# Tensor-engine instruction order inside the pipelined step of the GAT edge stage

A Trainium2 kernel in raw Bass, reviewed for correctness before it was run.

## The reference

~~~python
import numpy as np
import jax
import jax.numpy as jnp
def _softmax(x, axis=-1):
    return jax.nn.softmax(x, axis=axis)
def _gelu(x):
    return jax.nn.gelu(x, approximate=True)
def _silu(x):
    return jax.nn.silu(x)
def _sigmoid(x):
    return jax.nn.sigmoid(x)
def _layernorm(x, axis=-1, eps=1e-05):
    m = jnp.mean(x, axis=axis, keepdims=True)
    v = jnp.var(x, axis=axis, keepdims=True)
    return (x - m) / jnp.sqrt(v + eps)
def _scatter_add(tgt, idx, src, axis=0):
    return tgt.at[idx].add(src)
def _segment_sum(src, seg, n):
    return jax.ops.segment_sum(src, seg, n)
kernel_name = 'mk_gnn_preln_d2_gnn_r8_4a5d30'
def setup_inputs(seed: int=0):
    np.random.seed(seed)
    _w = jnp.asarray
    def _rec_inputs():
        import jax
        import jax.numpy as jnp
        _gk = jax.random.key(seed)
        x = -0.000202 + 1 * jax.random.normal(jax.random.fold_in(_gk, 1), (6250, 256), jnp.float32)
        _s = jax.random.randint(jax.random.fold_in(_gk, 2), (50000,), 0, 6250, jnp.int32)
        _d = jax.random.randint(jax.random.fold_in(_gk, 3), (50000,), 0, 6250, jnp.int32)
        _loop = jnp.arange(6250, dtype=jnp.int32)
        src = jnp.concatenate([_s, _d, _loop])
        dst = jnp.concatenate([_d, _s, _loop])
        _o = jnp.argsort(dst, stable=True)
        src = src[_o]
        dst = dst[_o]
        edge_attr_4 = 0.00121237 + 1.00026 * jax.random.normal(jax.random.fold_in(_gk, 12), (106250, 4), jnp.float32)
        edge_attr_8 = jax.random.uniform(jax.random.fold_in(_gk, 13), (106250, 8), jnp.float32, 0.0, 1)
        node_vec1 = jax.random.uniform(jax.random.fold_in(_gk, 14), (6250, 1), jnp.float32, 0.0, 1)
        return (x, src, dst, edge_attr_4, edge_attr_8, node_vec1)
    x, src, dst, edge_attr_4, edge_attr_8, node_vec1 = _rec_inputs()
    def _L0_gnn_setup():
        import jax, jax.numpy as jnp
        import numpy as np
        N = 3125
        E = 50000
        MUL = 64
        NB = 8
        RN = 64
        NUM_NEIGH = 16.0
        INV_SQRT3 = 1.0 / np.sqrt(3.0)
        def _forward(node_input, node_attr, edge_attr, edge_length_embedded, W_sc0, W_sc1, W_lin1_0, W_lin1_1, fc_w0, fc_w1, W_lin2_0, W_lin2_1, edge_src, edge_dst):
            Nn = node_input.shape[0]
            z = node_attr
            x0 = node_input[:, :MUL]
            x1 = node_input[:, MUL:].reshape(Nn, MUL, 3)
            inv_m = 1.0 / np.sqrt(MUL)
            s0 = x0 @ W_sc0 * z * inv_m
            s1 = jnp.einsum('nuc,uv->nvc', x1, W_sc1) * z[:, :, None] * inv_m
            h0 = x0 @ W_lin1_0 * z * inv_m
            h1 = jnp.einsum('nuc,uv->nvc', x1, W_lin1_1) * z[:, :, None] * inv_m
            hid = jax.nn.silu(edge_length_embedded @ fc_w0 / np.sqrt(NB))
            w = hid @ fc_w1 / np.sqrt(RN)
            wA, wB, wC, wD = (w[:, :MUL], w[:, MUL:2 * MUL], w[:, 2 * MUL:3 * MUL], w[:, 3 * MUL:])
            xs0 = h0[edge_src]
            xs1 = h1[edge_src]
            sh0 = edge_attr[:, :1]
            sh1 = edge_attr[:, 1:4]
            midA = wA * xs0 * sh0
            midD = wD * jnp.einsum('euc,ec->eu', xs1, sh1) * INV_SQRT3
            midB = (wB * xs0)[:, :, None] * sh1[:, None, :]
            midC = wC[:, :, None] * xs1 * sh0[:, None, :]
            mid0 = jnp.concatenate([midA, midD], axis=1)
            mid1 = jnp.concatenate([midB, midC], axis=1)
            inv_nb = 1.0 / np.sqrt(NUM_NEIGH)
            y0 = jax.ops.segment_sum(mid0, edge_dst, num_segments=Nn) * inv_nb
            y1 = jax.ops.segment_sum(mid1.reshape(mid1.shape[0], -1), edge_dst, num_segments=Nn).reshape(Nn, 2 * MUL, 3) * inv_nb
            inv_2m = 1.0 / np.sqrt(2 * MUL)
            o0 = y0 @ W_lin2_0 * z * inv_2m
            o1 = jnp.einsum('nuc,uv->nvc', y1, W_lin2_1) * z[:, :, None] * inv_2m
            c_s = np.float32(np.sin(np.pi / 8.0))
            c_x = np.float32(np.cos(np.pi / 8.0))
            out0 = c_s * s0 + c_x * o0
            out1 = c_s * s1 + c_x * o1
            return jnp.concatenate([out0, out1.reshape(Nn, 3 * MUL)], axis=1)
        key = jax.random.key(seed)
        ks = jax.random.split(key, 14)
        f32 = jnp.float32
        return {'node_input': jax.random.normal(ks[0], (N, 4 * MUL), f32), 'node_attr': jnp.ones((N, 1), f32), 'edge_src': jax.random.randint(ks[1], (E,), 0, N, dtype=jnp.int32), 'edge_dst': jax.random.randint(ks[2], (E,), 0, N, dtype=jnp.int32), 'edge_attr': jax.random.normal(ks[3], (E, 4), f32), 'edge_length_embedded': jax.random.uniform(ks[4], (E, NB), f32), 'W_sc0': jax.random.normal(ks[5], (MUL, MUL), f32), 'W_sc1': jax.random.normal(ks[6], (MUL, MUL), f32), 'W_lin1_0': jax.random.normal(ks[7], (MUL, MUL), f32), 'W_lin1_1': jax.random.normal(ks[8], (MUL, MUL), f32), 'fc_w0': jax.random.normal(ks[9], (NB, RN), f32), 'fc_w1': jax.random.normal(ks[10], (RN, 4 * MUL), f32), 'W_lin2_0': jax.random.normal(ks[11], (2 * MUL, MUL), f32), 'W_lin2_1': jax.random.normal(ks[12], (2 * MUL, MUL), f32)}
    _L0_gnn_all = _L0_gnn_setup()
    _L0_gnn_in = {k: v for k, v in _L0_gnn_all.items() if k in ('W_sc0', 'W_sc1', 'W_lin1_0', 'W_lin1_1', 'fc_w0', 'fc_w1', 'W_lin2_0', 'W_lin2_1')}
    del _L0_gnn_all
    def _L1_gnn_setup():
        import jax, jax.numpy as jnp
        import numpy as np
        N_NODES = 1250
        N_EDGES = 40000
        FEA = 256
        HID = 256
        HEADS = 4
        ODIM = HID // HEADS
        NEG_SLOPE = 0.2
        def _gat_layer(x, W, al, ar, b, src, dst):
            n = x.shape[0]
            z = (x @ W).reshape(n, HEADS, ODIM)
            el = jnp.sum(z * al, axis=-1)
            er = jnp.sum(z * ar, axis=-1)
            e = jax.nn.leaky_relu(el[src] + er[dst], negative_slope=NEG_SLOPE)
            e_max = jax.ops.segment_max(e, dst, num_segments=n)
            ex = jnp.exp(e - e_max[dst])
            denom = jax.ops.segment_sum(ex, dst, num_segments=n)
            alpha = ex / denom[dst]
            msg = z[src] * alpha[:, :, None]
            out = jax.ops.segment_sum(msg, dst, num_segments=n)
            out = out + x.reshape(n, HEADS, ODIM)
            out = out + b.reshape(HEADS, ODIM)
            out = jax.nn.elu(out)
            return out.reshape(n, HID)
        key = jax.random.key(seed)
        ks = jax.random.split(key, 12)
        inp = {'features': jax.random.normal(ks[0], (N_NODES, FEA), dtype=jnp.float32), 'src': jax.random.randint(ks[1], (N_EDGES,), 0, N_NODES, dtype=jnp.int32), 'dst': jax.random.randint(ks[2], (N_EDGES,), 0, N_NODES, dtype=jnp.int32), 'W0': jax.random.normal(ks[3], (FEA, HID), dtype=jnp.float32) * (1.0 / np.sqrt(FEA)), 'al0': jax.random.normal(ks[4], (HEADS, ODIM), dtype=jnp.float32) * 0.1, 'ar0': jax.random.normal(ks[5], (HEADS, ODIM), dtype=jnp.float32) * 0.1, 'b0': jnp.zeros((HID,), dtype=jnp.float32), 'W1': jax.random.normal(ks[6], (HID, HID), dtype=jnp.float32) * (1.0 / np.sqrt(HID)), 'al1': jax.random.normal(ks[7], (HEADS, ODIM), dtype=jnp.float32) * 0.1, 'ar1': jax.random.normal(ks[8], (HEADS, ODIM), dtype=jnp.float32) * 0.1, 'b1': jnp.zeros((HID,), dtype=jnp.float32)}
        return inp
    _L1_gnn_all = _L1_gnn_setup()
    _L1_gnn_in = {k: v for k, v in _L1_gnn_all.items() if k in ('W0', 'al0', 'ar0', 'b0', 'W1', 'al1', 'ar1', 'b1')}
    del _L1_gnn_all
    return {'x': x, 'src': src, 'dst': dst, 'edge_attr_4': edge_attr_4, 'edge_attr_8': edge_attr_8, 'node_vec1': node_vec1, 'L0_gnn_W_sc0': _L0_gnn_in['W_sc0'], 'L0_gnn_W_sc1': _L0_gnn_in['W_sc1'], 'L0_gnn_W_lin1_0': _L0_gnn_in['W_lin1_0'], 'L0_gnn_W_lin1_1': _L0_gnn_in['W_lin1_1'], 'L0_gnn_fc_w0': _L0_gnn_in['fc_w0'], 'L0_gnn_fc_w1': _L0_gnn_in['fc_w1'], 'L0_gnn_W_lin2_0': _L0_gnn_in['W_lin2_0'], 'L0_gnn_W_lin2_1': _L0_gnn_in['W_lin2_1'], 'L1_gnn_W0': _L1_gnn_in['W0'], 'L1_gnn_al0': _L1_gnn_in['al0'], 'L1_gnn_ar0': _L1_gnn_in['ar0'], 'L1_gnn_b0': _L1_gnn_in['b0'], 'L1_gnn_W1': _L1_gnn_in['W1'], 'L1_gnn_al1': _L1_gnn_in['al1'], 'L1_gnn_ar1': _L1_gnn_in['ar1'], 'L1_gnn_b1': _L1_gnn_in['b1']}
def reference(x, src, dst, edge_attr_4, edge_attr_8, node_vec1, L0_gnn_W_sc0, L0_gnn_W_sc1, L0_gnn_W_lin1_0, L0_gnn_W_lin1_1, L0_gnn_fc_w0, L0_gnn_fc_w1, L0_gnn_W_lin2_0, L0_gnn_W_lin2_1, L1_gnn_W0, L1_gnn_al0, L1_gnn_ar0, L1_gnn_b0, L1_gnn_W1, L1_gnn_al1, L1_gnn_ar1, L1_gnn_b1):
    import jax
    import jax.numpy as jnp
    def _L0_gnn_ref(node_input, node_attr, edge_src, edge_dst, edge_attr, edge_length_embedded, W_sc0, W_sc1, W_lin1_0, W_lin1_1, fc_w0, fc_w1, W_lin2_0, W_lin2_1):
        import jax, jax.numpy as jnp
        import numpy as np
        N = 3125
        E = 50000
        MUL = 64
        NB = 8
        RN = 64
        NUM_NEIGH = 16.0
        INV_SQRT3 = 1.0 / np.sqrt(3.0)
        def _forward(node_input, node_attr, edge_attr, edge_length_embedded, W_sc0, W_sc1, W_lin1_0, W_lin1_1, fc_w0, fc_w1, W_lin2_0, W_lin2_1, edge_src, edge_dst):
            Nn = node_input.shape[0]
            z = node_attr
            x0 = node_input[:, :MUL]
            x1 = node_input[:, MUL:].reshape(Nn, MUL, 3)
            inv_m = 1.0 / np.sqrt(MUL)
            s0 = x0 @ W_sc0 * z * inv_m
            s1 = jnp.einsum('nuc,uv->nvc', x1, W_sc1) * z[:, :, None] * inv_m
            h0 = x0 @ W_lin1_0 * z * inv_m
            h1 = jnp.einsum('nuc,uv->nvc', x1, W_lin1_1) * z[:, :, None] * inv_m
            hid = jax.nn.silu(edge_length_embedded @ fc_w0 / np.sqrt(NB))
            w = hid @ fc_w1 / np.sqrt(RN)
            wA, wB, wC, wD = (w[:, :MUL], w[:, MUL:2 * MUL], w[:, 2 * MUL:3 * MUL], w[:, 3 * MUL:])
            xs0 = h0[edge_src]
            xs1 = h1[edge_src]
            sh0 = edge_attr[:, :1]
            sh1 = edge_attr[:, 1:4]
            midA = wA * xs0 * sh0
            midD = wD * jnp.einsum('euc,ec->eu', xs1, sh1) * INV_SQRT3
            midB = (wB * xs0)[:, :, None] * sh1[:, None, :]
            midC = wC[:, :, None] * xs1 * sh0[:, None, :]
            mid0 = jnp.concatenate([midA, midD], axis=1)
            mid1 = jnp.concatenate([midB, midC], axis=1)
            inv_nb = 1.0 / np.sqrt(NUM_NEIGH)
            y0 = jax.ops.segment_sum(mid0, edge_dst, num_segments=Nn) * inv_nb
            y1 = jax.ops.segment_sum(mid1.reshape(mid1.shape[0], -1), edge_dst, num_segments=Nn).reshape(Nn, 2 * MUL, 3) * inv_nb
            inv_2m = 1.0 / np.sqrt(2 * MUL)
            o0 = y0 @ W_lin2_0 * z * inv_2m
            o1 = jnp.einsum('nuc,uv->nvc', y1, W_lin2_1) * z[:, :, None] * inv_2m
            c_s = np.float32(np.sin(np.pi / 8.0))
            c_x = np.float32(np.cos(np.pi / 8.0))
            out0 = c_s * s0 + c_x * o0
            out1 = c_s * s1 + c_x * o1
            return jnp.concatenate([out0, out1.reshape(Nn, 3 * MUL)], axis=1)
        return _forward(node_input, node_attr, edge_attr, edge_length_embedded, W_sc0, W_sc1, W_lin1_0, W_lin1_1, fc_w0, fc_w1, W_lin2_0, W_lin2_1, edge_src, edge_dst)
    def _L1_gnn_ref(features, src, dst, W0, al0, ar0, b0, W1, al1, ar1, b1):
        import jax, jax.numpy as jnp
        import numpy as np
        N_NODES = 1250
        N_EDGES = 40000
        FEA = 256
        HID = 256
        HEADS = 4
        ODIM = HID // HEADS
        NEG_SLOPE = 0.2
        def _gat_layer(x, W, al, ar, b, src, dst):
            n = x.shape[0]
            z = (x @ W).reshape(n, HEADS, ODIM)
            el = jnp.sum(z * al, axis=-1)
            er = jnp.sum(z * ar, axis=-1)
            e = jax.nn.leaky_relu(el[src] + er[dst], negative_slope=NEG_SLOPE)
            e_max = jax.ops.segment_max(e, dst, num_segments=n)
            ex = jnp.exp(e - e_max[dst])
            denom = jax.ops.segment_sum(ex, dst, num_segments=n)
            alpha = ex / denom[dst]
            msg = z[src] * alpha[:, :, None]
            out = jax.ops.segment_sum(msg, dst, num_segments=n)
            out = out + x.reshape(n, HEADS, ODIM)
            out = out + b.reshape(HEADS, ODIM)
            out = jax.nn.elu(out)
            return out.reshape(n, HID)
        x = _gat_layer(features, W0, al0, ar0, b0, src, dst)
        x = _gat_layer(x, W1, al1, ar1, b1, src, dst)
        return x
    h = jnp.maximum(_layernorm(x, axis=-1), 0.0)
    x = x + _L0_gnn_ref(h, node_vec1, src, dst, edge_attr_4, edge_attr_8, L0_gnn_W_sc0, L0_gnn_W_sc1, L0_gnn_W_lin1_0, L0_gnn_W_lin1_1, L0_gnn_fc_w0, L0_gnn_fc_w1, L0_gnn_W_lin2_0, L0_gnn_W_lin2_1)
    h = jnp.maximum(_layernorm(x, axis=-1), 0.0)
    x = x + _L1_gnn_ref(h, src, dst, L1_gnn_W0, L1_gnn_al0, L1_gnn_ar0, L1_gnn_b0, L1_gnn_W1, L1_gnn_al1, L1_gnn_ar1, L1_gnn_b1)
    return x
_drawn_inputs = setup_inputs
def setup_inputs(seed=0):
    import zlib
    import numpy as np
    out = dict(_drawn_inputs(seed))
    spreads = {'L1_gnn_b0': (0.0, 0.1), 'L1_gnn_b1': (0.0, 0.1)}
    factors = {}
    for name, (base, spread) in spreads.items():
        noise = np.random.default_rng([zlib.crc32(name.encode()), seed]).standard_normal(out[name].shape)
        drawn = base * np.exp(spread * noise) if base else spread * noise
        out[name] = jnp.asarray(drawn.astype(out[name].dtype))
    for name, factor in factors.items():
        out[name] = (out[name] * factor).astype(out[name].dtype)
    return out
~~~

## The kernel before

This version passed the check below.

Parts that the change does not touch are left out, as marked.

~~~python
from contextlib import ExitStack
import concourse.bass as bass
from concourse import mybir
F32 = mybir.dt.float32
I32 = mybir.dt.int32
ACT = mybir.ActivationFunctionType
ALU = mybir.AluOpType
AX = mybir.AxisListType
P = 128
N = 6250
E = 106250
D = 256
MUL = 64
HEADS = 4
HF = D // HEADS
NBAS = 8
RN = 64
G = 8
GE = G * P
NG = -(-E // GE)
NTILES = NG * G
EP = NG * GE
NW = 128
NB = 4
TW = NW // NB
PB = 2 * P
NPB = 2 * -(-(N + NW) // (2 * PB))
NC = NPB * PB
NT = NC // P
SPARE = NC - NW
QV = 3
VP = -(-(NG + NC // TW + 12) // QV)
VT = QV * VP
QT = VT // 4
REAL = NPB - 1
MIN_QUADS, MAX_QUADS = -(-NG // 4), -(-(NG + N // TW) // 4)
TR = G * HEADS
LANES = HEADS * (G + 1)
SCRATCH = 9476
ZW = D + 2 * HEADS
LOW = -1.0e38
EPS = 1e-5
INV_M = MUL ** -0.5
C_S = 0.3826834261417389
C_X = 0.9238795042037964
OUT_SCALE = C_X * (2 * MUL) ** -0.5 / 4.0 * RN ** -0.5
INV_SQRT3 = 3.0 ** -0.5
NEG_SLOPE = 0.2
class Mem:
    pass
def allocate(nc, ctx, io):
# ... lines 52 to 54 left out
    def sb(name, shape, dt=F32):
        return ctx.enter_context(nc.sbuf_tensor(name, shape, dt))
    def dram(name, shape, dt=F32):
        return nc.dram_tensor(name, shape, dt, kind="Internal").ap()
# ... lines 59 to 113 left out
PAIRS = 2 * D
X_SLOTS = 8
ROW_SLOTS = 3
# ... lines 117 to 124 left out
def front_stage(nc, m):
    io = m.io
    V = nc.vector
    with ExitStack() as ctx:
        def sem(name):
            return m.sems.enter_context(nc.semaphore("fr_" + name))
        def ps(name):
            return ctx.enter_context(nc.psum_tensor("fr_" + name, [P, 512], F32))
# ... lines 133 to 193 left out
        WEIGHTS = 2 + 2 + 3 + 6 + 6
# ... lines 195 to 300 left out
        def _(pool):
# ... lines 302 to 310 left out
            def lanes():
# ... lines 312 to 326 left out
                EACH = LANES // HEADS
# ... lines 328 to 692 left out
FIRST_DONE = 3
ROWS_DONE = FIRST_DONE + 11
TABLE_DONE = ROWS_DONE + 3 + 3 + 10
FLAGS_DONE = TABLE_DONE + 2
# ... lines 697 to 702 left out
STAGED = G + NB + 1
# ... lines 704 to 724 left out
def conv_stage(nc, m):
    V = nc.vector
    UNIT = 4
    BLOCKS = 8
    with ExitStack() as ctx:
        def sem(name):
            return m.sems.enter_context(nc.semaphore("ce_" + name))
# ... lines 732 to 763 left out
        ps_w = [ctx.enter_context(nc.psum_tensor(f"ce_w{q}", [P, UNIT, 4, MUL], F32)) for q in range(2)]
        ps_hid = ctx.enter_context(nc.psum_tensor("ce_hid", [P, GE // 2], F32))
        ps_part = ctx.enter_context(nc.psum_tensor("ce_part", [P, BLOCKS * MUL], F32))
        ps_sum = ctx.enter_context(nc.psum_tensor("ce_sum", [P, 4, NW], F32))
        ps_node = ctx.enter_context(nc.psum_tensor("ce_node", [P, 512], F32))
# ... lines 769 to 930 left out
        def _(pe):
# ... lines 932 to 935 left out
            def weights(v, u, q):
# ... lines 937 to 945 left out
                ins.then_inc(w_ready, 1)
            def tile_sums(v, u, q):
                pe.wait_ge(msg_ready, v * 2 + (q + 1 + UNIT))
                if q == 0:
# ... lines 950 to 1005 left out
            def step(quad, r, ahead):
                v = quad * 4 + r
                u = r % 2
                tile_sums(v, u, 0)
                if ahead >= 1:
                    hidden(v + 1)
# ... lines 1012 to 1014 left out
                if r == 3:
                    table(quad, 1)
                tile_sums(v, u, 1)
                if ahead >= 1:
                    weights(v + 1, 1 - u, 1)
# ... lines 1020 to 1158 left out
def gat_stage(nc, m, layer):
    V = nc.vector
    with ExitStack() as ctx:
        def sem(name):
            return m.sems.enter_context(nc.semaphore(f"ge{layer}_" + name))
        def sb(name, shape, dt=F32):
            return ctx.enter_context(nc.sbuf_tensor(f"ge{layer}_" + name, shape, dt))
        def ps(name, shape):
            return ctx.enter_context(nc.psum_tensor(f"ge{layer}_" + name, shape, F32))
# ... lines 1168 to 1219 left out
        FAC = 3 * NW
# ... lines 1221 to 1228 left out
        ROWS = 2 if layer == 0 else 1
# ... lines 1230 to 1232 left out
        (sp_done, pe_go, idx_ready, staged_ready, pool_go, rel_ready, hot_ready, pick_ready, hotT_ps, hotT_ready, er4_ps, er4_ready,
         er_ready, raw_ready, score_ready, eT_ready, ends_ready, lv_ready, state_ready, ini_ready, init_ready, fwd_ready,
         max_ready, maxT_ready, diff_ready, ex_ready, rows_scaled, rows_act_ready, half_summed, part_summed, sums_ready, scaled,
         summed, added) = [
            sem(n) for n in ("sp_done", "pe_go", "idx_ready", "staged_ready", "pool_go", "rel_ready", "hot_ready", "pick_ready",
                             "hotT_ps", "hotT_ready", "er4_ps", "er4_ready", "er_ready", "raw_ready", "score_ready",
                             "eT_ready", "ends_ready", "lv_ready", "state_ready", "ini_ready", "init_ready", "fwd_ready",
                             "max_ready", "maxT_ready", "diff_ready", "ex_ready", "rows_scaled", "rows_act_ready",
                             "half_summed", "part_summed", "sums_ready", "scaled", "summed", "added")]
        block = ctx.enter_context(nc.Block())
        def lanes(a):
# ... lines 1244 to 1326 left out
        def _(act):
            last_quad = load_last_quad(act, m)
            def copy_hotT(v):
                act.wait_ge(hotT_ps, v + 1)
                nc.scalar.copy(hotT, ps_hotT[:, 0:2 * P]).then_inc(hotT_ready, 1)
            def exponential(k, b=node):
                act.wait_ge(s_v, k + 1)
                nc.scalar.activation(b.h, b.x, ACT.Relu, scale=-1.0).then_inc(s_neg, 1)
                act.wait_ge(s_neg, k + 1)
                nc.scalar.activation(b.h, b.h, ACT.Exp, scale=-1.0).then_inc(s_ex, 1)
                act.wait_ge(s_ex, k + 1)
                nc.scalar.activation(b.ps[:, :], b.h, ACT.Copy, bias=-1.0).then_inc(s_em, 1)
            def rows(k, t):
                act.wait_ge(s_pZ, k * 2 + (t + 1))
                if t == 0:
                    act.wait_ge(st_rows, k * 16 + 16)
                nc.scalar.copy(node.rows[:, t * ZW:(t + 1) * ZW], ps_node[:, 0:ZW]).then_inc(s_rows, 1)
            def last_rows(k, t, b):
                act.wait_ge(s_pZ, k * 2 + (t + 1))
                if t == 0 and b is node:
                    act.wait_ge(st_rows, k * 16 + 16)
                nc.scalar.copy(b.rows[:, t * ZW:(t + 1) * ZW], b.tables[t][:, 0:ZW]).then_inc(s_rows, 1)
            groups = [stage_sources(nc, act, m, r, idx[r], idx_ready) for r in range(4)]
            for r in range(4):
                stage_places(nc, act, m, r, groups[r], staged[r], columns[r], staged_ready)
            for v in range(2):
                copy_hotT(v)
            def exponentials(v, r, u):
                act.wait_ge(diff_ready, v + 1)
                nc.scalar.activation(numerators(r), lanes(diff[u]), ACT.Exp).then_inc(ex_ready, 1)
                nc.scalar.activation(fac[u][:, :], m.fac_mask[:, :], ACT.Exp, bias=fd[u][:, 0:1]).then_inc(ex_ready, 1)
            exponentials(0, 0, 0)
            def step(quad, r, ahead):
                v = quad * 4 + r
                u = r % 2
                if ahead >= 2:
                    copy_hotT(v + 2)
                if ahead >= 4:
                    group = stage_sources(nc, act, m, v + 4, idx[r], idx_ready)
                act.wait_ge(ex_ready, v * 2 + 2)
                for k in range(1, G, 2):
                    for h in range(HEADS):
                        at = k * ZW + D + h
                        ins = nc.scalar.activation(head_rows(r, k, h), head_rows(r, k, h), ACT.Copy,
                                                   scale=zg[r][:, at:at + 1])
                ins.then_inc(rows_act_ready, 1)
                act.wait_ge(part_summed, v + 5)
                act.wait_ge(summed, v + 1)
                nc.scalar.copy(sums, ps_part[:, 0:D + HEADS]).then_inc(sums_ready, 1)
                if ahead >= 1:
                    exponentials(v + 1, (r + 1) % 4, 1 - u)
                if r == 1:
                    exponential(quad)
                if r >= 2 and layer == 0:
                    rows(quad, r - 2)
                if ahead >= 4:
                    act.wait_ge(pick_ready, v + 1)
                    stage_places(nc, act, m, v + 4, group, staged[r], columns[r], staged_ready)
            all_steps(act, last_quad, step)
            first, lead = load_rest(act, m, last_quad)
            with act.Fori(first, REAL, 2) as n:
                k = n + lead
                exponential(k)
                exponential(k + 1, second)
                if layer == 0:
                    for t in range(2):
                        last_rows(k, t, node)
                    for t in range(2):
                        last_rows(k + 1, t, second)
        @block.gpsimd
        def _(pool):
            last_quad = load_last_quad(pool, m)
            def step(quad, r, ahead):
                v = quad * 4 + r
                pool.wait_ge(idx_ready, v + 1).then_inc(pool_go, 1)
                for q, released in ((0, half_summed), (1, part_summed)):
                    pool.wait_ge(released, v + 1).then_inc(pool_go, 1)
                    for k in range(q, G, 2):
                        nc.gpsimd.indirect_dma_start(
                            zg[r][:, k * ZW:(k + 1) * ZW], None, m.z_rows[layer],
                            bass.IndirectOffsetOnAxis(ap=idx[r][:, k:k + 1], axis=0)).then_inc(got[r], 16)
            pool.sem_inc(half_summed, 4)
            all_steps(pool, last_quad, step)
        @block.tensor
        def _(pe):
            last_quad = load_last_quad(pe, m)
            def transpose_hot(v, r):
                pe.wait_ge(er4_ready, v + 1).then_inc(pe_go, 1)
                for q in range(2):
                    ins = nc.tensor.transpose(ps_hotT[:, q * P:(q + 1) * P], hot[r][:, q * P:(q + 1) * P], m.ident[:])
                ins.then_inc(hotT_ps, 1)
            def block_er(v, r, loaded):
                pe.wait_ge(hot_ready, v + 1)
                pe.wait_ge(hotT_ready, v + 1)
                pe.wait_ge(er_in[r], loaded)
                nc.tensor.matmul(ps_er4, selT, erw[r], start=True, stop=True).then_inc(er4_ps, 1)
            def spread_er(v):
                pe.wait_ge(hotT_ready, v + 2)
                W = NB * HEADS
                for q in range(2):
                    ins = nc.tensor.matmul(ps_er[:, q * W:(q + 1) * W], hotT[:, q * P:(q + 1) * P], er4,
                                           start=(q == 0), stop=True, skip_group_check=True)
                ins.then_inc(er_ready, 1)
            def transpose_scores(v, u):
                pe.wait_ge(score_ready, v + 1).then_inc(pe_go, 1)
                nc.tensor.transpose(eT, score[u], m.ident[:]).then_inc(eT_ready, 1)
            def line_up(v):
                pe.wait_ge(ends_ready, v + 1).then_inc(pe_go, 1)
                for k in range(2):
                    at = slice(k * LANES, (k + 1) * LANES)
                    ins = nc.tensor.matmul(lv[:, at], ends[:, P - 1 + k:P + k], m.perm[:, at],
                                           start=(k == 0), stop=True, skip_group_check=True)
                ins.then_inc(lv_ready, 1)
            def hand_back(v):
                pe.wait_ge(state_ready, v + 1).then_inc(pe_go, 1)
                for k in range(2):
                    ins = nc.tensor.matmul(ini[:, k:k + 1], state[:, k * LANES:(k + 1) * LANES], m.ident[0:1, 0:1],
                                           start=(k == 0), stop=True, skip_group_check=True)
                ins.then_inc(ini_ready, 1)
            def transpose_max(v):
                pe.wait_ge(max_ready, v + 1).then_inc(pe_go, 1)
                nc.tensor.transpose(ps_max, top, m.ident[0:LANES, 0:LANES]).then_inc(maxT_ready, 1)
            def factors(v, u):
                pe.wait_ge(ex_ready, v * 2 + 2)
                pe.wait_ge(added, v + 1)
                nc.tensor.matmul(ps_sum[u][:, FAC:FAC + 2], m.lane_sel[:, 0:P], fac[u][:, 0:2],
                                 start=True, stop=True, skip_group_check=True)
                nc.tensor.matmul(ps_sum[u][0:HEADS, FAC + 2:FAC + 3], m.lane_sel[:, P:], fac[u][:, 2:3],
                                 start=False, stop=True, skip_group_check=True)
            def tile_sums(v, r, q):
                if q == 0:
                    pe.wait_ge(rows_scaled, v + 1)
                    pe.wait_ge(sums_ready, v + 1)
                else:
                    pe.wait_ge(rows_act_ready, v + 1)
                for j in range(NB):
                    k = 2 * j + q
                    ins = nc.tensor.matmul(ps_part[j * TW:(j + 1) * TW, 0:D + HEADS], one_hot(r, k),
                                           zg[r][:, k * ZW:k * ZW + D + HEADS], start=(q == 0), stop=(q == 1),
                                           skip_group_check=True)
                return ins
            def window_sums(v, u):
                pe.wait_ge(sums_ready, v + 2)
                pe.wait_ge(pick_ready, v + 1)
                for c in range(2):
                    nc.tensor.matmul(ps_sum[u][:, c * NW:(c + 1) * NW], sums[:, c * P:(c + 1) * P], pick[u],
                                     start=False, stop=True, skip_group_check=True)
                nc.tensor.matmul(ps_sum[u][0:HEADS, 2 * NW:3 * NW], sums[:, D:D + HEADS], pick[u],
                                 start=False, stop=True, skip_group_check=True).then_inc(summed, 1)
            def spread(k, b=node):
                pe.wait_ge(s_den, k + 1)
                if b is node:
                    pe.wait_ge(s_rows, k * ROWS + ROWS)
                for c in range(2):
                    ins = nc.tensor.matmul(b.ps[:, c * PB:(c + 1) * PB], m.headsel[:, c, :], b.den,
                                           start=(c == 0), stop=True, skip_group_check=True)
                ins.then_inc(s_pR, 1)
            def table(k, t):
                pe.wait_ge(s_hT, k + 2)
                if t == 1:
                    pe.wait_ge(s_rows, k * 2 + 3)
                for c in range(2):
                    ins = nc.tensor.matmul(ps_node[:, 0:ZW], node.hT[:, c * PB + t * P:c * PB + (t + 1) * P],
                                           m.wz[1][:, c, :], start=(c == 0), stop=(c == 1))
                ins.then_inc(s_pZ, 1)
            def last_table(k, t, b):
                pe.wait_ge(s_hT, k + 2)
                for c in range(2):
                    ins = nc.tensor.matmul(b.tables[t][:, 0:ZW], b.hT[:, c * PB + t * P:c * PB + (t + 1) * P],
                                           m.wz[1][:, c, :], start=(c == 0), stop=(c == 1))
                ins.then_inc(s_pZ, 1)
            def to_rows(k, b=node):
                pe.wait_ge(s_hT, k + 2)
                for t in range(2):
                    for c in range(2):
                        ins = nc.tensor.transpose(b.ps[:, t * D + c * P:t * D + (c + 1) * P],
                                                  b.hT[:, c * PB + t * P:c * PB + (t + 1) * P], m.ident[:])
                ins.then_inc(s_pT, 1)
            pe.sem_inc(sums_ready, 1)
            pe.sem_inc(part_summed, 4)
            pe.sem_inc(hotT_ready, 1)
            block_er(0, 0, 16)
            transpose_hot(0, 0)
            spread_er(0)
            block_er(1, 1, 16)
            transpose_hot(1, 1)
            transpose_scores(0, 0)
            line_up(0)
            hand_back(0)
            transpose_max(0)
            spread_er(1)
            block_er(2, 2, 16)
            transpose_hot(2, 2)
            transpose_scores(1, 1)
            def step(quad, r, ahead):
                v = quad * 4 + r
                u = r % 2
                if ahead >= 1:
                    line_up(v + 1)
                tile_sums(v, r, 0).then_inc(half_summed, 1)
                if ahead >= 1:
                    hand_back(v + 1)
                if ahead >= 2:
                    spread_er(v + 2)
                if ahead >= 3:
                    block_er(v + 3, (r + 3) % 4, quad * 16 + (16 if r == 0 else 32))
                tile_sums(v, r, 1).then_inc(part_summed, 1)
                if ahead >= 1:
                    transpose_max(v + 1)
                if r == 0:
                    spread(quad)
                if r >= 2 and layer == 0:
                    table(quad, r - 2)
                if r == 2 and layer == 1:
                    to_rows(quad)
                if ahead >= 3:
                    transpose_hot(v + 3, (r + 3) % 4)
                if ahead >= 2:
                    transpose_scores(v + 2, u)
                factors(v, u)
                window_sums(v, u)
            all_steps(pe, last_quad, step)
            first, lead = load_rest(pe, m, last_quad)
            with pe.Fori(first, REAL, 2) as n:
                k = n + lead
                spread(k)
                spread(k + 1, second)
                if layer == 0:
                    for t in range(2):
                        last_table(k, t, node)
                    for t in range(2):
                        last_table(k + 1, t, second)
                else:
                    to_rows(k)
                    to_rows(k + 1, second)
        @block.vector
        def _(dve):
            last_quad = load_last_quad(dve, m)
            cols = m.nodes[:, 0:2 * NC].rearrange("p (c n) -> p c n", c=2)
            den = m.nodes[0:HEADS, 2 * NC:3 * NC]
            def one_hots(v, r):
                dve.wait_ge(staged_ready, v + 1)
                relative_places(V, rel.rearrange("p (q j) -> p j q", j=NB), staged[r]).then_inc(rel_ready, 1)
                V.tensor_tensor(selT.rearrange("p (j n) -> p j n", j=NB),
                                m.drop[:, :].rearrange("p (o n) -> p o n", o=1).broadcast_to([P, NB, TW]),
                                staged[r][:, G:G + NB].rearrange("p (j o) -> p j o", o=1).broadcast_to([P, NB, TW]),
                                ALU.is_equal)
                dve.wait_ge(rel_ready, v + 1)
                one_hots_of(V, m, hot[r], rel).then_inc(hot_ready, 1)
            def node_picks(v, r):
                picked_nodes(V, pick[r % 2], columns[r], staged[r]).then_inc(pick_ready, 1)
            def place_er(v):
                dve.wait_ge(er4_ps, v + 1)
                V.tensor_tensor(er4.rearrange("p (j h) -> p j h", j=NB),
                                m.quarters[:, :].rearrange("p (j o) -> p j o", o=1).broadcast_to([P, NB, HEADS]),
                                ps_er4.rearrange("p (o h) -> p o h", o=1).broadcast_to([P, NB, HEADS]),
                                ALU.mult).then_inc(er4_ready, 1)
            def scores(v, r, gathered):
                dve.wait_ge(er_ready, v + 1)
                dve.wait_ge(got[r], gathered)
                el = zg[r].rearrange("p (a q w) -> p q a w", q=2, w=ZW)[:, :, :, D:D + HEADS]
                er = ps_er[:, 0:TR].rearrange("p (q a h) -> p q a h", q=2, h=HEADS)
                both = raw.rearrange("p (a q h) -> p q a h", q=2, h=HEADS)
                V.tensor_tensor(both, el, er, ALU.add).then_inc(raw_ready, 1)
                dve.wait_ge(raw_ready, v + 1)
                by_tile = raw.rearrange("p (k h) -> p k h", k=G)
                V.scalar_tensor_tensor(lanes(score[r % 2]), by_tile, NEG_SLOPE, by_tile, ALU.mult, ALU.max
                                       ).then_inc(score_ready, 1)
            def within_tiles(v, u, loaded):
                dve.wait_ge(eT_ready, v + 1)
                dve.wait_ge(seg_in[u], loaded)
                V.tensor_tensor_scan(ends[:, 0:P], seg[u][:, 0:P], eT, start_at, ALU.add, ALU.max)
                V.tensor_tensor_scan(ends[:, 2 * P - 1:P - 1:-1], seg[u][:, P:0:-1], eT[:, ::-1], LOW, ALU.add, ALU.max
                                     ).then_inc(ends_ready, 1)
            def over_tiles(v, u):
                dve.wait_ge(lv_ready, v + 1)
                V.tensor_tensor_scan(state[:, 0:LANES], run[u][:, 0:LANES], lv[:, 0:LANES], LOW, ALU.add, ALU.max)
                V.tensor_tensor_scan(state[:, 2 * LANES - 1:LANES - 1:-1], run[u][:, 2 * LANES - 1:LANES - 1:-1],
                                     lv[:, 2 * LANES - 1:LANES - 1:-1], LOW, ALU.add, ALU.max).then_inc(state_ready, 1)
            def into_tiles(v, u):
                dve.wait_ge(ini_ready, v + 1)
                V.tensor_copy(ends[:, P - 1:P + 1], ini).then_inc(init_ready, 1)
                dve.wait_ge(init_ready, v + 1)
                V.tensor_tensor_scan(top, seg[u][:, 0:P], eT, ends[:, P - 1:P], ALU.add, ALU.max).then_inc(fwd_ready, 1)
                V.tensor_tensor(start_at, ends[:, P - 1:P], m.lane_low[:], ALU.add)
            def finish_tiles(v, u):
                dve.wait_ge(fwd_ready, v + 1)
                V.tensor_tensor_scan(top[:, ::-1], seg[u][:, P:0:-1], top[:, ::-1], ends[:, P:P + 1], ALU.add, ALU.max
                                     ).then_inc(max_ready, 1)
                dve.wait_ge(max_ready, v + 1)
                V.scalar_tensor_tensor(fd[u][:, :], ends[:, P - 1:P], seg[u][:, 0:1], top[:, 0:1],
                                       ALU.add, ALU.subtract)
            def differences(v, u):
                dve.wait_ge(maxT_ready, v + 1)
                V.tensor_tensor(lanes(diff[u]), lanes(score[u]), lanes(ps_max), ALU.subtract).then_inc(diff_ready, 1)
            def scale_rows(r, first, last):
                by_tile = zg[r].rearrange("p (k w) -> p k w", w=ZW)[:, first:last:2]
                rows = by_tile[:, :, 0:D].rearrange("p k (h f) -> p k h f", h=HEADS)
                by = by_tile[:, :, D:D + HEADS].rearrange("p k (h o) -> p k h o", o=1)
                return V.tensor_tensor(rows, rows, by.broadcast_to([P, len(range(first, last, 2)), HEADS, HF]), ALU.mult)
            def scale_even_rows(v, r):
                dve.wait_ge(ex_ready, v * 2 + 1)
                scale_rows(r, 0, NB)
                scale_rows(r, NB, G).then_inc(rows_scaled, 1)
            def scale_first(v, u, base):
                dve.wait_ge(summed, v + 2)
                dve.wait_ge(added, v + 2)
                first = cols[:, :, bass.ds(base, 1)]
                V.tensor_tensor(first, first, ps_sum[u][:, FAC:FAC + 2].rearrange("p (c o) -> p c o", o=1), ALU.mult)
                V.tensor_tensor(den[:, bass.ds(base, 1)], den[:, bass.ds(base, 1)], ps_sum[u][0:HEADS, FAC + 2:FAC + 3],
                                ALU.mult).then_inc(scaled, 1)
            def add_window(v, u, base):
                dve.wait_ge(scaled, v + 2)
                window = cols[:, :, bass.ds(base, NW)]
                V.tensor_tensor(window, window, ps_sum[u][:, 0:2 * NW].rearrange("p (c n) -> p c n", c=2), ALU.add)
                dwin = den[:, bass.ds(base, NW)]
                V.tensor_tensor(dwin, dwin, ps_sum[u][0:HEADS, 2 * NW:3 * NW], ALU.add).then_inc(added, 1)
            def denominators(n, k, windows, b=node):
                if b is node:
                    dve.wait_ge(added, windows)
                    dve.wait_ge(s_pR, k + 1)
                V.tensor_scalar(b.den, den[:, bass.ds(n * PB, PB)], 1e-30, None, ALU.max).then_inc(s_max, 1)
                dve.wait_ge(s_max, k + 1)
                V.reciprocal(b.den, b.den).then_inc(s_den, 1)
            def node_state(n, k, loaded, b=node):
                x, t = chunks(b.x), chunks(b.ps[:, :])
                dve.wait_ge(x_in, loaded)
                dve.wait_ge(s_pR, k + 2)
                V.tensor_tensor(t, cols[:, :, bass.ds(n * PB, PB)], t, ALU.mult).then_inc(s_t, 1)
                dve.wait_ge(s_t, k + 1)
                for c in range(2):
                    ins = V.scalar_tensor_tensor(x[:, c, :], x[:, c, :], m.bias[layer][:, c:c + 1], t[:, c, :],
                                                 ALU.add, ALU.add)
                ins.then_inc(s_v, 1)
            def clear_sums(n):
                every = chunks(m.nodes[:, 0:3 * NC], 3)
                V.tensor_copy(every[:, :, bass.ds(n * PB, PB)],
                              node.zero.rearrange("p (c o) -> p c o", c=1).broadcast_to([P, 3, PB]))
            def elu(k, b=node):
                dve.wait_ge(s_em, k + 1)
                if layer == 0 and b is node:
                    dve.wait_ge(st_hT, k * 16 + 16)
                V.scalar_tensor_tensor(b.hT, b.x, 0.0, b.ps[:, :], ALU.max, ALU.add).then_inc(s_hT, 1)
            def output(k, loaded, b=node):
                dve.wait_ge(s_pT, k + 1)
                dve.wait_ge(skip_in, loaded)
                if b is node:
                    dve.wait_ge(st_rows, k * 16 + 16)
                V.tensor_tensor(b.rows[:, 0:2 * D], b.ps[:, :], b.skip, ALU.add).then_inc(s_rows, 1)
            V.memset(node.zero, 0.0)
            dve.sem_inc(s_pR, 1)
            V.memset(ps_sum[1][:], 0.0).then_inc(added, 1)
            V.memset(start_at, LOW)
            for u in range(2):
                V.memset(score[u], LOW)
                V.memset(diff[u], 0.0)
            dve.sem_inc(summed, 1)
            one_hots(0, 0)
            place_er(0)
            one_hots(1, 1)
            scores(0, 0, 16 * G)
            place_er(1)
            within_tiles(0, 0, 32)
            over_tiles(0, 0)
            into_tiles(0, 0)
            finish_tiles(0, 0)
            differences(0, 0)
            one_hots(2, 2)
            scores(1, 1, 16 * G)
            place_er(2)
            scale_even_rows(0, 0)
            within_tiles(1, 1, 32)
            slot = Mem()
            def step(quad, r, ahead):
                v = quad * 4 + r
                u = r % 2
                if r == 0:
                    slot.n = load_block(dve, m, quad)
                if r == 0:
                    slot.base = load_base(dve, m, v - 1)
                base = slot.base
                if ahead >= 1:
                    over_tiles(v + 1, 1 - u)
                scale_first(v - 1, 1 - u, base)
                add_window(v - 1, 1 - u, base)
                if r == 0:
                    denominators(slot.n, quad, quad * 4 + 2)
                if r == 2:
                    elu(quad)
                if r == 3 and layer == 1:
                    output(quad, quad * 16 + 16)
                if ahead >= 3:
                    one_hots(v + 3, (r + 3) % 4)
                node_picks(v, r)
                if ahead >= 1:
                    into_tiles(v + 1, 1 - u)
                if ahead >= 3:
                    place_er(v + 3)
                if ahead >= 1:
                    finish_tiles(v + 1, 1 - u)
                if ahead >= 2:
                    scores(v + 2, (r + 2) % 4, quad * 128 + (128 if r < 2 else 256))
                if r < 3:
                    slot.base = load_base(dve, m, v)
                if ahead >= 1:
                    differences(v + 1, 1 - u)
                    scale_even_rows(v + 1, (r + 1) % 4)
                if ahead >= 2:
                    within_tiles(v + 2, u, quad * 64 + ((r + 2) // 2 + 1) * 32)
# ... lines 1736 to 1770 left out
def kernel(**inputs):
# ... lines 1772 to 1801 left out
    io = {k: nc.dram_tensor(k, v.shape, mybir.dt.from_np(v.dtype), kind="ExternalInput").ap() for k, v in arrays.items()}
    io["out"] = nc.dram_tensor("out", (NC, D), F32, kind="ExternalOutput").ap()
# ... lines 1804 to 1807 left out
~~~

## The change

The edit reorders the tensor engine's work within one window step of `gat_stage`. The odd half of the tile sums now follows `hand_back` directly, so `part_summed` is raised earlier, and the gathers and the scalar engine's copy of `sums` can start sooner. The transposed running maximum moves ahead of `block_er`, so that the softmax differences and exponentials of the next window begin earlier. No instruction, buffer or semaphore count changes; only the program order on one queue does.

~~~diff
--- before.py
+++ after.py
@@ -1525,15 +1525,15 @@
                     line_up(v + 1)
                 tile_sums(v, r, 0).then_inc(half_summed, 1)
                 if ahead >= 1:
                     hand_back(v + 1)
+                tile_sums(v, r, 1).then_inc(part_summed, 1)
                 if ahead >= 2:
                     spread_er(v + 2)
+                if ahead >= 1:
+                    transpose_max(v + 1)
                 if ahead >= 3:
                     block_er(v + 3, (r + 3) % 4, quad * 16 + (16 if r == 0 else 32))
-                tile_sums(v, r, 1).then_inc(part_summed, 1)
-                if ahead >= 1:
-                    transpose_max(v + 1)
                 if r == 0:
                     spread(quad)
                 if r >= 2 and layer == 0:
                     table(quad, r - 2)
~~~

## The check

The check is the build for the chip, then a run in the instruction-level simulator with its race detector on. The run must end, and the outputs must be finite and agree with the reference within bounds. The ways it can end:

A. it passes
B. a data race: two accesses to the same memory (SBUF, PSUM or DRAM) that nothing orders, a PSUM bank conflict among them
C. a semaphore race: a wait that different increments can meet, or an increment or clear that is not ordered with a wait and can change what the wait sees
D. deadlock or hang: instructions wait on each other for ever, whether the build finds the cycle, the simulator stops, or the run times out
E. NaN or inf turns up in an output or on the way
F. wrong values: finite, but they differ from the reference by more than the check allows
G. a read of memory that was never written or still holds another tile's data, or an access out of bounds
H. the build refuses the kernel: no space, an operand or instruction that the hardware rules do not allow, or a check of the builder such as low-precision accumulation
I. the chip stops the program with an error

## The review, before the run

Only the PE queue changes. Its new order in step v is: `line_up(v+1)`, `tile_sums(v,r,0)`, `hand_back(v+1)`, `tile_sums(v,r,1)`, `spread_er(v+2)`, `transpose_max(v+1)`, `block_er(v+3)`, and the rest as before. The increments per step are the same, so the question is whether each wait can still be met in this order.

**Early `tile_sums(v,r,1)`.** It waits for `rows_act_ready >= v+1`. ACT raises that after `ex_ready >= 2v+2`, which the previous step's `exponentials` supply. At v=0 the prologue's `exponentials(0, 0, 0)` does. ACT's `copy_hotT(2)` before it needs `hotT_ps >= 3`, which the prologue's three `transpose_hot` calls give. This wait is safe.

**`part_summed`.** It starts at 4, so step 0 makes it 5 and meets ACT's `part_summed, v + 5`. Pool's refill of the odd tiles of `zg[r]` is still released after their last PE reader. Safe.

**`ps_part` accumulation.** The q=0 and q=1 halves now have less between them. `start=(q == 0)` is unchanged, and ACT reads only after `part_summed`. Safe.

**`spread_er(v+2)`.** It needs `hotT_ready >= v+4`. At v=0 that is the initial 1 plus copies 0, 1 and 2, which is 4. Its write of `ps_er` follows `scores(v+1)` through `score_ready` and `transpose_scores(v+1)`, as before. Safe.

**`er4` reuse.** `place_er(v+3)` overwrites `er4` after `er4_ps >= v+4`. That comes from `block_er(v+3)`, still behind `spread_er(v+2)` on PE. Safe.

**`transpose_max(v+1)` before `block_er(v+3)`.** This is the place that deserves the least trust. PE now blocks in `pe.wait_ge(max_ready, v + 1)`, which for the argument v+1 means `max_ready >= v+2`. The only visible producer is DVE's `finish_tiles(v+1)`.

The DVE step runs `into_tiles(v + 1, 1 - u)`, then `place_er(v + 3)`, then `finish_tiles(v + 1, 1 - u)`. `place_er(v+3)` starts with `dve.wait_ge(er4_ps, v + 1)`, here `er4_ps >= v+4`. That count comes from `block_er(v+3)`, which PE now issues behind `transpose_max(v+1)`.

With numbers at v=0 (r=0, many windows ahead because `MIN_QUADS` is 26, so both `ahead >= 3` branches are live):

- The prologue issues `block_er` for 0, 1 and 2, so `er4_ps` = 3. It runs `finish_tiles(0, 0)`, so `max_ready` = 1.
- PE passes `line_up(1)`, the even sums, `hand_back(1)`, the odd sums and `spread_er(2)`. It then stops in `transpose_max(1)`, needing `max_ready >= 2`.
- DVE passes `over_tiles(1)`, the window addition, `one_hots(3)`, `node_picks(0)` and `into_tiles(1)`. It then stops in `place_er(3)`, needing `er4_ps >= 4`.
- The fourth `er4_ps` is `block_er(3)`, behind PE's stop. The second `max_ready` is `finish_tiles(1)`, behind DVE's stop.

Neither queue can pass its wait. The visible initial `sem_inc` calls cover `sums_ready`, `part_summed`, `hotT_ready`, `half_summed`, `s_pR`, `summed`, and nothing for `max_ready` or `er4_ps`. In the old order `block_er(v+3)` preceded `transpose_max(v+1)`, matching DVE. The Trainium skill's "Debugging Trainium Hangs" lists an unsatisfiable set of semaphore waits among kernel-level hang causes, and this is one. PE's reordering is no escape: the Trainium skill's "TensorE: Matmul & The Clock Gate" limits it to weight loads pulled ahead while matmuls stay in program order.

The other engines cannot help. ACT then waits for `diff_ready >= 2`, which DVE raises only after `maxT_ready`. Pool raises neither semaphore.

**Earlier failures.** The front and convolution stages are untouched. The GAT prologue is unchanged, and no new unordered access appears before the stop. Shapes, dtypes, bank use and numerics are the same, so the build has nothing new to refuse. The stop comes in the first step of the first GAT layer.

Chances: A 2, B 2, C 1, D 93, E 0, F 1, G 0, H 1, I 0.

Forecast: D.

## The result

The version deadlocked.

~~~text
DeadlockException: Deadlock detected!
simulate(): machine quiescent with 10 timeline(s) still parked — deadlock:
  core 0 I-10981: parked on SemWait { wait: SyncWait { sync_type: semaphore, id: 207, ant_name: Some("ge0_diff_ready"), wait_mode: sem_ge_reg, wait_value: None, wait_reg: Some("SP_tmp_4903") }, receive_overhead_ns: 0 }
  core 0 I-11055: parked on DeviceAcquire { device: Engine { engine: Activation, component: WAIT_STAGE }, role: OTHER, parts: DeviceParts { mask: 65535, mode: 0 } }
  core 0 I-5548: parked on SemWait { wait: SyncWait { sync_type: semaphore, id: 207, ant_name: Some("ge0_diff_ready"), wait_mode: sem_ge_reg, wait_value: None, wait_reg: Some("Activation_tmp_5545") }, receive_overhead_ns: 8 }
  core 0 I-5549: parked on DeviceAcquire { device: Engine { engine: Activation, component: WAIT_STAGE }, role: OTHER, parts: DeviceParts { mask: 65535, mode: 0 } }
  core 0 I-6140: parked on SemWait { wait: SyncWait { sync_type: semaphore, id: 185, ant_name: Some("ge0_idx_ready"), wait_mode: sem_ge_reg, wait_value: None, wait_reg: Some("Pool_tmp_6138") }, receive_overhead_ns: 8 }
  core 0 I-6431: parked on SemWait { wait: SyncWait { sync_type: semaphore, id: 205, ant_name: Some("ge0_max_ready"), wait_mode: sem_ge_reg, wait_value: None, wait_reg: Some("PE_tmp_6405") }, receive_overhead_ns: 12 }
  core 0 I-7032: parked on SemWait { wait: SyncWait { sync_type: semaphore, id: 193, ant_name: Some("ge0_er4_ps"), wait_mode: sem_ge_reg, wait_value: None, wait_reg: Some("DVE_tmp_7018") }, receive_overhead_ns: 7 }
  core 0 I-7034: parked on DeviceAcquire { device: Engine { engine: DVE, component: WAIT_STAGE }, role: OTHER, parts: DeviceParts { mask: 65535, mode: 0 } }
  core 0 I-7036: parked on DeviceAcquire { device: Engine { engine: DVE, component: WAIT_STAGE }, role: OTHER, parts: DeviceParts { mask: 65535, mode: 0 } }
  core 0 I-7038: parked on DeviceAcquire { device: Engine { engine: DVE, component: WAIT_STAGE }, role: OTHER, parts: DeviceParts { mask: 65535, mode: 0 } }
  Core 0: PE waits for DVE, DVE waits for PE.
  The program has branches, so an instruction said to be still to come may never run.
  Core 0: PE is stuck at I-6431 (EventSemaphore, just before kernel.py:1448): ge0_max_ready (Sem205) is 1 and must be >= 2. DVE I-7034 (TensorScalarPtr, kernel.py:1614) would add 1, but comes 1 instruction after I-7032, where DVE is stuck; 6 more instructions would add to it.
[cut]
~~~

## The repair

A later version passed the same check. Against the failing version:

~~~diff
--- before.py
+++ after.py
@@ -1523,22 +1523,22 @@
                 u = r % 2
                 if ahead >= 1:
                     line_up(v + 1)
                 tile_sums(v, r, 0).then_inc(half_summed, 1)
                 if ahead >= 1:
                     hand_back(v + 1)
                 tile_sums(v, r, 1).then_inc(part_summed, 1)
                 if ahead >= 2:
                     spread_er(v + 2)
+                if ahead >= 3:
+                    block_er(v + 3, (r + 3) % 4, quad * 16 + (16 if r == 0 else 32))
                 if ahead >= 1:
                     transpose_max(v + 1)
-                if ahead >= 3:
-                    block_er(v + 3, (r + 3) % 4, quad * 16 + (16 if r == 0 else 32))
                 if r == 0:
                     spread(quad)
                 if r >= 2 and layer == 0:
                     table(quad, r - 2)
                 if r == 2 and layer == 1:
                     to_rows(quad)
                 if ahead >= 3:
                     transpose_hot(v + 3, (r + 3) % 4)
                 if ahead >= 2:
~~~

## Why

**The fault.** Two engines took the same pair of handshakes in opposite orders. The edit moved `transpose_max(v + 1)` on the tensor engine above `block_er(v + 3, ...)`. The vector engine's step was not changed.

PE, in program order after the edit:
- `transpose_max(v + 1)` begins with `pe.wait_ge(max_ready, v + 1)`.
- `block_er(v + 3, ...)` comes after it and ends with `.then_inc(er4_ps, 1)`.

DVE, in program order, unchanged:
- `place_er(v + 3)` begins with `dve.wait_ge(er4_ps, v + 1)`.
- `finish_tiles(v + 1, 1 - u)` comes after it and raises `max_ready`.

So PE's waiter stands before the increment that DVE needs, and DVE's waiter stands before the increment that PE needs.

**The count.**
- In the shown code only `finish_tiles` raises `max_ready`. The DVE prologue calls it once, in `finish_tiles(0, 0)`, so the semaphore is 1.
- The PE prologue has used that value in `transpose_max(0)`. The first step, v = 0, calls `transpose_max(1)`, which asks for 2.
- The PE prologue runs `block_er` for 0, 1 and 2, so `er4_ps` is 3. In the first step `place_er(3)` asks for 4, which only `block_er(3, ...)` gives.

The message agrees: "ge0_max_ready (Sem205) is 1 and must be >= 2". It names DVE I-7034 as the next to add 1, one instruction after I-7032, and I-7032 is parked on `ge0_er4_ps`. It also sums up the cycle: "PE waits for DVE, DVE waits for PE."

**The other parked timelines.** An Activation timeline is parked on `ge0_diff_ready`. Its `exponentials(1, ...)` needs `differences(1, ...)`, which stands after `finish_tiles(1, ...)` on DVE. The SP timeline on the same semaphore fits this too, though its code is not printed. The Pool timeline on `ge0_idx_ready` waits for staging whose increments are also not printed.

**Why the same order is safe in the prologue.** In the prologues both engines finish the maximum of window 0 first and handle window 2's `er` afterwards: `transpose_max(0)` before `block_er(2, 2, 16)`, and `finish_tiles(0, 0)` before `place_er(2)`. In the step DVE has the reverse order, and PE must follow it.

**The repair.** It puts `block_er(v + 3, ...)` back ahead of `transpose_max(v + 1)`; those are its only moved lines. PE then gives the fourth `er4_ps` before it asks for the second `max_ready`. What `block_er(3, ...)` itself waits for does not depend on the maximum:
- `hot_ready` comes from `one_hots(3, 3)`, earlier on DVE than `place_er(3)`.
- `hotT_ready >= 4` is already required by `spread_er(2)` just ahead of it.
- `er_in` is a load whose issue is not printed; that it arrives is known only from the pass.

DVE therefore passes `place_er(3)` and reaches `finish_tiles(1, ...)`. This removes the cycle: the two orders agree again, and no wait or count was changed.

The repaired version keeps the rest of the edit: `tile_sums(v, r, 1)` directly after `hand_back(v + 1)`, and `spread_er(v + 2)` after that. It passed, so those moves do not by themselves cause the deadlock.

**Not settled.** The value of `er4_ps` is not in the printed part of the message; 3 is a count from the code. Moving `finish_tiles` above `place_er` on DVE would also align the two orders; not run. No timing is shown, so whether the earlier odd sums help is unknown.

## On a chip

A chip would hang as well: each wait can be met only by an instruction behind the other engine's wait. This rests on the code and on the Trainium skill's "PSUM — Partial Sum Buffer", which gives VectorE a strict FIFO and TensorE program order for its matmuls, with only weight loads overlapping.

## The review in hindsight

The review was right, in both cause and letter. The deciding step was to set the two engines' step orders side by side: "DVE step runs `into_tiles(v + 1, 1 - u)`, then `place_er(v + 3)`, then `finish_tiles(v + 1, 1 - u)`". It then asked where PE now issues the `block_er` that `place_er` needs.

The numbers held. It predicted `max_ready` = 1 against a need of 2 in the first step of the first GAT layer, DVE stopped at `er4_ps`, and ACT left waiting for `diff_ready`. The message shows PE at 1 of 2, DVE on `ge0_er4_ps` and Activation on `ge0_diff_ready`.

It also cleared the early odd sums and the `spread_er` move, and the repaired version, which keeps both, passed. It did not remark that the prologue uses the opposite order, which explains why `transpose_max` ahead of `block_er` works there and not in the step.

## What to carry to other kernels

When instructions are reordered on one engine, list for each moved block the semaphore it waits on and the one it raises, and find both partners in the other engine's program order. If engine X now waits for a count of a before raising a count of b, engine Y waits for that count of b before raising that count of a, and nothing else supplies either count, the pair stops for ever even though every count still balances. Check the steady-state step separately from the prologue, because an order that is safe in one can be the reverse of what the other needs.
